# A change to a kernel

A Trainium2 kernel in raw Bass. Each change is traced through the code before it is run; then its result is given, and at the end why.

## The kernel

This version passes the check below. Parts that the changes do not touch are left out, as marked.

~~~python
from contextlib import ExitStack
import numpy as np
import concourse.bass as bass
from concourse import mybir
F32 = mybir.dt.float32
I32 = mybir.dt.int32
U32 = mybir.dt.uint32
BF16 = mybir.dt.bfloat16
ALU = mybir.AluOpType
ACT = mybir.ActivationFunctionType
AX = mybir.AxisListType
C = 128
T = 56
# ... lines 14 to 16 left out
PAIRS = H // 2
ROWS = 2 * T
KC = 125
KCH = KEYS // KC
SB = 3
SW = KEYS // SB
# ... lines 23 to 31 left out
HF = 16
NOPE = 32
ROPE = 32
RANK = 16
KD = RANK + ROPE
THETA = 100000.0
E = 8
I0 = 64
F1 = 512
FB = F1 // C
# ... lines 42 to 46 left out
    def sem(name):
        mine.append(nc.alloc_semaphore(ph + name))
        return mine[-1]
# ... lines 50 to 54 left out
def norm_phase(nc, res, src_gate, want_rms, ph):
    XT, XN, UPD = res["XT"], res["XN"], res["UPD"]
    tokens = res["tokens"]
    W, N = chunks_of(tokens)
    with ExitStack() as ctx:
        sem = phase_semaphores(nc, ctx, ph)
        sb = lambda n, s: ctx.enter_context(nc.sbuf_tensor(ph + n, s, F32))
# ... lines 62 to 81 left out
        def cols(n):
# ... lines 83 to 139 left out
        sem = phase_semaphores(nc, ctx, ph)
# ... lines 141 to 158 left out
            dve.tensor_copy(res["identb"][:, :], res["ident"][:, :]).then_inc(made, 1)
# ... lines 160 to 163 left out
def xattn_phase(nc, res, w, mask, ph):
    XN, UPD, B = res["XN"], res["UPD"], res["B"]
    tokens = res["tokens"]
    masked = mask is not None
    W, N = chunks_of(tokens)
    PARTS = SLOTS * 2 * DH
    DEPTH = PARTS + 2
    HALF = PAIRS // 2
    VD = 2 * DH + 1
    with ExitStack() as ctx:
        sem = phase_semaphores(nc, ctx, ph)
        sb = lambda n, s, d=F32: ctx.enter_context(nc.sbuf_tensor(ph + n, s, d))
        pb = lambda n, s: ctx.enter_context(nc.psum_tensor(ph + n, s, F32))
# ... lines 177 to 191 left out
        mx = sb("mx", [ROWS, PAIRS])
        mpart = sb("mpart", [ROWS, PAIRS, 2], BF16)
        pT = sb("pT", [KC, 2, KCH * ROWS])
# ... lines 195 to 236 left out
        s_done = sem("s_done")
        s_taken = sem("s_taken")
# ... lines 239 to 243 left out
        p_ready = sem("p_ready")
# ... lines 245 to 252 left out
        out_done = sem("out_done")
        out_taken = sem("out_taken")
# ... lines 255 to 328 left out
        def _(pool):
# ... lines 330 to 335 left out
            def split_keys(b):
                for u in range(SB):
                    cols = slice(u * SW, (u + 1) * SW)
# ... lines 339 to 376 left out
        def _(pe):
            def keys(b, s, u):
                pe.matmul(misc_ps[:, 0:SW], wk[:, :], ctxT[:, s, u * SW:(u + 1) * SW], start=True, stop=True).then_inc(k_done, 1)
            def taken_keys(b, u):
                pe.wait_ge(k32_ready, SB * b + u + 1)
            def values(s, u):
                for jj in range(VJ):
                    j = u * VJ + jj
                    mm = pe.matmul(misc_ps[0:KC, jj * C:(jj + 1) * C], ctxT[:, s, j * KC:(j + 1) * KC], wv[:, :], start=True, stop=True)
                mm.then_inc(v_done, 1)
            def sum_penalties(b):
                pe.wait_ge(pen0_ready, b + 1)
                for j in range(KCH):
                    mm = pe.matmul(misc_ps[:, 0:T], ones[0:KC, 0:C], pen0[:, j, :], start=(j == 0), stop=(j == KCH - 1))
                mm.then_inc(live_done, 1)
            def place_queries(b):
                if masked:
                    pe.wait_ge(qlive_ready, b + 1)
                for p in range(PAIRS):
                    for part in range(3):
                        x = qlive[:, part, :] if masked else qpart[:, part, bass.ds(b * T, T)]
                        mm = pe.matmul(misc_ps[0:PARTS, p * T:(p + 1) * T], res["qsel"][:, part, p, :], x, start=(part == 0), stop=(part == 2))
                mm.then_inc(qpack_done, 1)
            def turn_maxima(b, g):
                pe.wait_ge(mpart_ready, 2 * b + g + 1)
                for tt in range(HALF):
                    mm = pe.matmul(misc_ps[PARTS:DEPTH, tt * ROWS:(tt + 1) * ROWS], mpart[:, g * HALF + tt, :], res["identb"][0:ROWS, 0:ROWS], start=True, stop=True)
                mm.then_inc(mT_done, 1)
            def row_scores(i, s, t, first):
# ... lines 406 to 412 left out
                for k in range(SB):
                    mm = pe.matmul(score_ps[0:ROWS, k, 0:SW], qpack[0:PARTS, s, t, :, :].rearrange("x h q -> x (h q)"), kpack[0:PARTS, s, t, k * SW:(k + 1) * SW], start=True, stop=True)
                mm.then_inc(s_done, 1)
            def key_scores(b, s, t, first):
# ... lines 417 to 422 left out
                for k in range(SB):
# ... lines 424 to 426 left out
                    for jj in range(TB):
                        j = k * TB + jj
                        mm = pe.matmul(sT_ps[0:KC, k, jj * ROWS:(jj + 1) * ROWS], kpack[:, s, t, j * KC:(j + 1) * KC], qpack[:, s, t, :, :].rearrange("x h q -> x (h q)"),
                                       start=not masked, stop=(not masked or jj == TB - 1))
                mm.then_inc(t_done, 1)
            def weigh(b, s, t, first):
# ... lines 433 to 439 left out
                for j in range(KCH):
                    g = j % 4
                    mm = pe.matmul(pv_ps[32 * g:32 * g + 32, (t % HALF) * ROWS:(t % HALF + 1) * ROWS], vx[:, s, j, t, :], pT[:, t % 2, j * ROWS:(j + 1) * ROWS], start=(j < 4), stop=(j >= KCH - 4))
                mm.then_inc(pv_done, 1)
            def select(b):
                pe.wait_ge(pv_taken, 2 * b + 2)
                for t in range(PAIRS):
                    mm = pe.matmul(misc_ps[0:ROWS, t * VD:(t + 1) * VD], pv_sb[:, t // HALF, (t % HALF) * ROWS:(t % HALF + 1) * ROWS], res["groupsum"][:, :], start=True, stop=True)
                mm.then_inc(sel_done, 1)
            def turn(b):
                pe.wait_ge(onrm_ready, b + 1)
                pe.transpose(misc_ps[:, 0:ROWS], o_nrm[:, :, :].rearrange("r p d -> r (p d)"), res["ident"][0:ROWS, 0:ROWS]).then_inc(turn_done, 1)
            def project(b):
                pe.wait_ge(oT_ready, b + 1)
                pe.matmul(misc_ps[:, 0:T], wo[:, :], oT[:, 0:T], start=True, stop=False)
                pe.matmul(misc_ps[:, 0:T], wo[:, :], oT[:, T:ROWS], start=False, stop=True).then_inc(out_done, 1)
# ... lines 456 to 557 left out
        def _(act):
            def exps(b, t, first):
                n = PAIRS * b + t
                act.wait_ge(t_done, n + 1)
                if not (first and t < 2):
                    act.wait_ge(pv_done, n - 1)
                act.activation(pT[:, t % 2, :].rearrange("p (k w) -> p k w", k=SB), sT_ps[0:KC, :, 0:TB * ROWS], ACT.Exp).then_inc(p_ready, 1)
# ... lines 565 to 569 left out
            def take_values(b, s, u):
                act.wait_ge(v_done, SB * b + u + 1)
                act.activation(vx[:, s, u * VJ:(u + 1) * VJ, :, 0:2 * DH], misc_ps[0:KC, :].rearrange("k (j p d) -> k j p d", p=PAIRS, d=2 * DH), ACT.Copy).then_inc(v_ready, 1)
            def take_queries(b, s):
                act.wait_ge(qpack_done, b + 1)
                for hh in range(2):
                    act.activation(qpack[0:PARTS, s, :, hh, :], misc_ps[0:PARTS, 0:PAIRS * T].rearrange("x (p q) -> x p q", q=T), ACT.Copy, scale=res["slothead"][:, hh:hh + 1]).then_inc(qpack_ready, 1)
            def take_maxima(b, s, g):
                act.wait_ge(mT_done, 2 * b + g + 1)
                act.activation(qpack[PARTS:DEPTH, s, g * HALF:(g + 1) * HALF, :, :].rearrange("x p h q -> x (p h q)"), misc_ps[PARTS:DEPTH, 0:HALF * ROWS], ACT.Copy).then_inc(mT_ready, 1)
            def take_pv(b, half):
                act.wait_ge(pv_done, PAIRS * b + HALF * (half + 1))
                act.activation(pv_sb[:, half, :], pv_ps[:, 0:4 * ROWS], ACT.Copy).then_inc(pv_taken, 1)
            def take_turned(b):
                act.wait_ge(turn_done, b + 1)
                act.activation(oT[:, 0:T], misc_ps[:, 0:T], ACT.Identity, bias=bias[:, 3:4])
                act.activation(oT[:, T:ROWS], misc_ps[:, T:ROWS], ACT.Copy).then_inc(oT_ready, 1)
            def take_out(b):
                act.wait_ge(out_done, b + 1)
                act.activation(UPD[:, bass.ds(b * T, T)], misc_ps[:, 0:T], ACT.Identity, bias=bias[:, 2:3]).then_inc(out_taken, 1)
# ... lines 590 to 617 left out
            for n in range(N):
                cols = slice(n * W, (n + 1) * W)
                act.wait_ge(q32_ready, n + 1)
                act.activation(qpart[:, 0, cols], q32[:, cols], ACT.Copy).then_inc(q0_ready, 1)
                act.wait_ge(qrest_ready, n + 1)
                act.activation(qpart[:, 1, cols], q32[:, cols], ACT.Copy).then_inc(q1_ready, 1)
# ... lines 624 to 638 left out
        def _(dve):
            def take_scores(b, s, t):
                dve.wait_ge(s_done, PAIRS * b + t + 1)
                out3 = scratch[:, :].rearrange("r (k w) -> r k w", k=SB)
                if masked:
# ... lines 644 to 647 left out
                    dve.tensor_tensor_reduce(out3, score_ps[0:ROWS, :, 0:SW], m3, 1.0, -3.0e38, ALU.add, ALU.max, mx[:, t:t + 1]).then_inc(s_taken, 1)
                else:
                    dve.tensor_reduce(mx[:, t:t + 1], score_ps[0:ROWS, :, 0:SW], AX.XY, ALU.max).then_inc(s_taken, 1)
            def split_maxima(b, g):
                cols = slice(g * HALF, (g + 1) * HALF)
                n = 2 * b + g + 1
                dve.wait_ge(s_taken, PAIRS * b + (g + 1) * HALF)
                if masked:
                    dve.tensor_scalar(rowlive[:, :], mx[:, cols], MASKED / 2, None, ALU.is_gt).then_inc(rowlive_ready, 1)
                    dve.wait_ge(rowlive_ready, n)
                    dve.scalar_tensor_tensor(nmax[:, :], mx[:, cols], -1.0, rowlive[:, :], ALU.mult, ALU.mult).then_inc(nmax_ready, 1)
                    dve.wait_ge(nmax_ready, n)
                    dve.tensor_copy(mpart[:, cols, 0], nmax[:, :]).then_inc(nmax_step, 1)
                    dve.wait_ge(nmax_step, n)
                    dve.tensor_tensor(mpart[:, cols, 1], nmax[:, :], mpart[:, cols, 0], ALU.subtract).then_inc(mpart_ready, 1)
                else:
                    dve.tensor_scalar(mpart[:, cols, 0], mx[:, cols], -1.0, None, ALU.mult).then_inc(nmax_step, 1)
                    dve.wait_ge(nmax_step, n)
                    dve.scalar_tensor_tensor(mpart[:, cols, 1], mx[:, cols], -1.0, mpart[:, cols, 0], ALU.mult, ALU.subtract).then_inc(mpart_ready, 1)
            def split_keys(b, u, before):
                part = kpart[:, 0, u * SW:(u + 1) * SW]
                dve.wait_ge(k32_ready, SB * b + u + 1)
                if u == 0 and before is not None:
                    s, count = before
                    for half in range(2):
                        dve.wait_ge(kpack_dma[s][half], count)
                dve.tensor_copy(part, krest[:, u % 2, :]).then_inc(k0_ready, 1)
                dve.wait_ge(k0_ready, SB * b + u + 1)
                dve.tensor_tensor(krest[:, u % 2, :], krest[:, u % 2, :], part, ALU.subtract).then_inc(krest_ready, 1)
            def find_live(b):
# ... lines 678 to 682 left out
                dve.tensor_tensor(qlive[:, :, :], qpart[:, :, bass.ds(b * T, T)], live[:, :].unsqueeze(1).to_broadcast([C, 3, T]), ALU.mult).then_inc(qlive_ready, 1)
            def normalise(b):
                dve.wait_ge(sel_done, b + 1)
                sel = misc_ps[0:ROWS, 0:PAIRS * VD].rearrange("r (p d) -> r p d", d=VD)
                dve.reciprocal(rrow[:, :], sel[:, :, 2 * DH]).then_inc(recip_ready, 1)
                own = res["rowsel"][0:ROWS, :].unsqueeze(1).to_broadcast([ROWS, PAIRS, 2 * DH])
                dve.tensor_tensor(o_sel[:, :, :], sel[:, :, 0:2 * DH], own, ALU.mult).then_inc(osel_ready, 1)
                dve.wait_ge(recip_ready, b + 1)
                dve.wait_ge(osel_ready, b + 1)
                dve.tensor_tensor(o_nrm[:, :, :], o_sel[:, :, :], rrow[:, :].unsqueeze(2).to_broadcast([ROWS, PAIRS, 2 * DH]), ALU.mult).then_inc(onrm_ready, 1)
# ... lines 693 to 705 left out
            for n in range(N):
                dve.wait_ge(q_done, n + 1)
                cols = slice(n * W, (n + 1) * W)
                dve.tensor_scalar(q32[:, cols], misc_ps[:, 0:W], bias[:, 0:1], float(DH) ** -0.5, ALU.add, ALU.mult).then_inc(q32_ready, 1)
                dve.wait_ge(q0_ready, n + 1)
                dve.tensor_tensor(q32[:, cols], q32[:, cols], qpart[:, 0, cols], ALU.subtract).then_inc(qrest_ready, 1)
                dve.wait_ge(qrest_ready, n + 1)
                dve.wait_ge(q1_ready, n + 1)
                dve.tensor_tensor(qpart[:, 2, cols], q32[:, cols], qpart[:, 1, cols], ALU.subtract).then_inc(q2_ready, 1)
# ... lines 715 to 720 left out
def rms_phase(nc, res, src, dst, w, ph):
    W, N = chunks_of(res["tokens"])
    with ExitStack() as ctx:
        sem = phase_semaphores(nc, ctx, ph)
# ... lines 725 to 739 left out
        def _(act):
            for n in range(N):
                act.activation(sq[:, n, :], src[:, n * W:(n + 1) * W], ACT.Square).then_inc(sq_ready, 1)
# ... lines 743 to 746 left out
        def _(dve):
            for n in range(N):
                dve.wait_ge(sd_ready, n + 1)
                dve.reciprocal(sd[:, n, :], sd[:, n, :]).then_inc(rrms_ready, 1)
                dve.wait_ge(rrms_ready, n + 1)
                dve.scalar_tensor_tensor(dst[:, n * W:(n + 1) * W], src[:, n * W:(n + 1) * W], w, sd[:, n, :], ALU.mult, ALU.mult).then_inc(dst_ready, 1)
class Steps:
    def __init__(self, eng, sem):
        self.eng, self.sem, self.n = eng, sem, 0
    def __call__(self, ins):
        self.n += 1
        ins.then_inc(self.sem, 1)
        self.eng.wait_ge(self.sem, self.n)
# ... lines 760 to 768 left out
def moe_phase(nc, res, w, ph):
    HN, UPD = res["HN"], res["UPD"]
    tokens = res["tokens"]
    NT = tokens // ROWS
    W, N = chunks_of(tokens)
    G = E // 2 + 1
    units = [(n, q) for n in range(N) for q in range(G)]
    with ExitStack() as ctx:
        sem = phase_semaphores(nc, ctx, ph)
        sb = lambda n, s, d=F32: ctx.enter_context(nc.sbuf_tensor(ph + n, s, d))
        pb = lambda n, s: ctx.enter_context(nc.psum_tensor(ph + n, s, F32))
# ... lines 780 to 796 left out
        u_ps = pb("u_ps", [C, 2, 512])
# ... lines 798 to 820 left out
        def _(sp):
            for dst, src in weights:
                sp.dma_start(dst[tuple(slice(None) for _ in dst.shape)], src).then_inc(w_dma, 16)
        @block.tensor
        def _(pe):
            pe.wait_ge(w_dma, NW)
            for t in range(NT):
                mm = pe.matmul(r_ps[0:ROWS, t * E:(t + 1) * E], HN[:, t * ROWS:(t + 1) * ROWS], wgate[:, :], start=True, stop=True)
            mm.then_inc(logits_done, 1)
# ... lines 830 to 836 left out
            for k, (n, q) in enumerate(units):
# ... lines 838 to 842 left out
                pe.matmul(u_ps[0:m, k % 2, 0:W], wu[:, q, 0:m], x, start=True, stop=True).then_inc(g_done, 1)
                if k >= 2:
                    pe.wait_ge(hid_ready, k - 1)
                for tt in range(W // ROWS):
# ... lines 847 to 850 left out
                    mm = pe.transpose(c_ps[0:m, k % 2, tt * ROWS:(tt + 1) * ROWS], wide, res["ident"][0:ROWS, 0:ROWS])
                mm.then_inc(c_done, 1)
# ... lines 853 to 856 left out
        def _(pool):
            pool.wait_ge(comb_ready, 1)
            for t in range(NT):
                pool.tensor_copy(comb_wide[:, t, :].rearrange("r (e i) -> r e i", i=I0), comb[:, t, :].unsqueeze(2).to_broadcast([ROWS, E + 1, I0])).then_inc(wide_ready, 1)
        @block.scalar
        def _(act):
            act.wait_ge(max_off, 1)
            act.activation(probs[:, :, :], probs[:, :, :], ACT.Exp).then_inc(exp_ready, 1)
# ... lines 865 to 871 left out
        def _(dve):
# ... lines 873 to 878 left out
            dve.tensor_tensor(probs[:, :, :], probs[:, :, :], each(stat[:, :]), ALU.subtract).then_inc(max_off, 1)
            dve.wait_ge(exp_ready, 1)
            step(dve.tensor_reduce(stat[:, :], probs[:, :, :], AX.X, ALU.add))
            step(dve.reciprocal(stat[:, :], stat[:, :]))
            step(dve.tensor_tensor(probs[:, :, :], probs[:, :, :], each(stat[:, :]), ALU.mult))
            top_two(dve, step, probs[:, :, :], best[:, :, :], where[:, :, :], wheref[:, :, :], iota[:, :], one_hot[:, :, :, :])
            step(dve.tensor_tensor(stat[:, :], best[:, :, 0], best[:, :, 1], ALU.add))
            step(dve.reciprocal(stat[:, :], stat[:, :]))
            step(dve.tensor_tensor(one_hot[:, 0, :, :], one_hot[:, 0, :, :], one_hot[:, 1, :, :], ALU.add))
            step(dve.tensor_tensor(probs[:, :, :], probs[:, :, :], one_hot[:, 0, :, :], ALU.mult))
            step(dve.memset(comb[:, :, E:E + 1], 1.0))
            dve.tensor_tensor(comb[:, :, 0:E], probs[:, :, :], each(stat[:, :]), ALU.mult).then_inc(comb_ready, 1)
            def take(n):
                dve.wait_ge(y_done, (n + 1) * G)
                cols = slice(n * W, (n + 1) * W)
                dve.tensor_tensor(UPD[:, cols], UPD[:, cols], y_ps[:, 0:W], ALU.add).then_inc(y_taken, 1)
            for k, (n, q) in enumerate(units):
# ... lines 896 to 899 left out
                dve.tensor_tensor(hid[0:m, k % 2, :], sg[0:m, k % 2, :], u_ps[0:m, k % 2, 0:W], ALU.mult).then_inc(hu_ready, 1)
                dve.wait_ge(hu_ready, k + 1)
                dve.wait_ge(c_done, k + 1)
                dve.tensor_tensor(hid[0:m, k % 2, :], hid[0:m, k % 2, :], c_ps[0:m, k % 2, 0:W], ALU.mult).then_inc(hid_ready, 1)
# ... lines 904 to 906 left out
def expert_ffn_phase(nc, res, w, ph):
    XN, UPD = res["XN"], res["UPD"]
    tokens, B = res["tokens"], res["B"]
    W, N = chunks_of(tokens)
    BW = W // T
    with ExitStack() as ctx:
        sem = phase_semaphores(nc, ctx, ph)
        sb = lambda n, s, d=F32: ctx.enter_context(nc.sbuf_tensor(ph + n, s, d))
        pb = lambda n, s: ctx.enter_context(nc.psum_tensor(ph + n, s, F32))
# ... lines 916 to 928 left out
        wt = sb("wt", [B, 4])
# ... lines 930 to 947 left out
        hs_ready = sem("hs_ready")
# ... lines 949 to 955 left out
        def _(sp):
            for dst, src in small + [(w1, w["w1"]), (w2, w["w2"])]:
                sp.dma_start(dst[tuple(slice(None) for _ in dst.shape)], src).then_inc(w_dma, 16)
        def over_chunks(eng, chunk):
            chunk(0, True)
            if N > 1:
                with eng.Fori(1, N) as n:
                    chunk(n, False)
        @block.tensor
        def _(pe):
# ... lines 966 to 970 left out
            def up(n, e, first):
                x = XN[:, bass.ds(n * W, W)]
                for f in range(FB):
                    if not (first and e == 0):
                        pe.wait_ge(hs_ready, FB * (E * n + e - 1) + f + 1)
                    pe.matmul(h_ps[:, f, 0:W], w1[:, e, f * C:(f + 1) * C], x, start=True, stop=True).then_inc(h_done, 1)
            def down(n, e, first):
                pe.wait_ge(hs_ready, FB * (E * n + e) + FB)
                if not (first and e < 2):
                    pe.wait_ge(y_taken, E * n + e - 1)
                for f in range(FB):
                    mm = pe.matmul(y_ps[:, e % 2, 0:W], w2[:, e, f, :], hs[:, e % 2, f, :], start=(f == 0), stop=(f == FB - 1))
                mm.then_inc(y_done, 1)
            def chunk(n, first):
                for e in range(E):
# ... lines 986 to 988 left out
                    elif not first:
# ... lines 990 to 993 left out
        def _(act):
            act.wait_ge(diff_ready, 1)
            act.activation(wt[:, 0:1], wt[:, 0:1], ACT.Exp).then_inc(exp_ready, 1)
            act.wait_ge(w_dma, NW)
            def chunk(n, first):
                for e in range(E):
                    for f in range(FB):
# ... lines 1001 to 1003 left out
                        act.activation(hs[:, e % 2, f, :], h_ps[:, f, 0:W], ACT.Gelu, bias=b1[:, e, f:f + 1]).then_inc(hs_ready, 1)
            over_chunks(act, chunk)
        @block.vector
        def _(dve):
            step = Steps(dve, route)
            step(dve.memset(ones[:, :], 1.0))
            step(dve.memset(wt[:, :], 0.0))
            step(dve.tensor_reduce(pooled[:, :], XN[:, :].rearrange("c (b t) -> c b t", t=T), AX.X, ALU.add))
            dve.tensor_scalar(pooled[:, :], pooled[:, :], 1.0 / T, None, ALU.mult).then_inc(pooled_ready, 1)
# ... lines 1013 to 1015 left out
            top_two(dve, step, lg[:, :, :], best[:, :, :], where[:, :, :], wheref[:, :, :], iota[0:B, :], one_hot[:, :, :, :])
            dve.tensor_tensor(wt[:, 0:1], best[:, 0, 1:2], best[:, 0, 0:1], ALU.subtract).then_inc(diff_ready, 1)
            dve.wait_ge(exp_ready, 1)
            step(dve.tensor_scalar(wt[:, 1:2], wt[:, 0:1], 1.0, None, ALU.add))
            step(dve.reciprocal(wt[:, 2:3], wt[:, 1:2]))
            step(dve.tensor_tensor(wt[:, 3:4], wt[:, 0:1], wt[:, 2:3], ALU.mult))
            step(dve.tensor_scalar(comb[:, :], one_hot[:, 0, 0, :], wt[:, 2:3], None, ALU.mult))
            step(dve.scalar_tensor_tensor(comb[:, :], one_hot[:, 1, 0, :], wt[:, 3:4], comb[:, :], ALU.mult, ALU.add))
            dve.tensor_tensor(diag[:, :, :], comb[:, :].unsqueeze(2).to_broadcast([B, E, B]), res["ident"][0:B, 0:B].unsqueeze(1).to_broadcast([B, E, B]), ALU.mult).then_inc(diag_ready, 1)
            dve.wait_ge(spread, 1)
            dve.tensor_copy(cw[:, :, :], r_ps[:, 0:E * B].rearrange("c (e b) -> c e b", b=B)).then_inc(cw_ready, 1)
            dve.wait_ge(cw_ready, 1)
            def chunk(n, first):
                cols = bass.ds(n * W, W)
                for e in range(E):
                    k = E * n + e
                    dve.wait_ge(y_done, k + 1)
                    weight = cw[:, e, bass.ds(n * BW, BW)].unsqueeze(2).to_broadcast([C, BW, T])
                    y3 = y_ps[:, e % 2, 0:W].rearrange("c (b t) -> c b t", t=T)
                    dst = UPD[:, cols] if e == 0 else part[:, e % 2, :]
                    if e >= 2:
                        dve.wait_ge(added, (E - 1) * n + e - 2)
                    dve.scalar_tensor_tensor(dst.rearrange("c (b t) -> c b t", t=T), y3, b2[:, e:e + 1], weight, ALU.add, ALU.mult).then_inc(y_taken, 1)
                    dve.wait_ge(y_taken, k + 1)
                    if e:
                        if e >= 2:
                            dve.wait_ge(added, (E - 1) * n + e - 1)
                        dve.tensor_tensor(UPD[:, cols], UPD[:, cols], part[:, e % 2, :], ALU.add).then_inc(added, 1)
            over_chunks(dve, chunk)
def store_phase(nc, res, gate, out, ph):
    XT, UPD = res["XT"], res["UPD"]
    W, N = chunks_of(res["tokens"])
    with ExitStack() as ctx:
        sem = phase_semaphores(nc, ctx, ph)
        x_ready = sem("x_ready")
        stored = sem("stored")
        block = ctx.enter_context(nc.Block())
        @block.vector
        def _(dve):
            for n in range(N):
                cols = slice(n * W, (n + 1) * W)
                dve.scalar_tensor_tensor(XT[:, cols], UPD[:, cols], gate, XT[:, cols], ALU.mult, ALU.add).then_inc(x_ready, 1)
        @block.sync
        def _(sp):
            for n in range(N):
                sp.wait_ge(x_ready, n + 1)
                sp.dma_start(out[:, n * W:(n + 1) * W], XT[:, n * W:(n + 1) * W]).then_inc(stored, 16)
            sp.wait_ge(stored, 16 * N)
# ... lines 1064 to 1070 stand in the diff
        pb = lambda n, s: ctx.enter_context(nc.psum_tensor(ph + n, s, F32))
        wcos = sb("wcos", [C, PAIRS + 1, C])
        wsin = sb("wsin", [C, PAIRS + 1, C])
        wqn = sb("wqn", [2 * NOPE, PAIRS, C])
        wkvb = sb("wkvb", [2 * NOPE, PAIRS, 2 * RANK])
        wo = sb("wo", [2 * NOPE, PAIRS, C])
        wlat = sb("wlat", [C, 2 * RANK])
        tabs = sb("tabs", [C, 2, T])
        causal = sb("causal", [C, T])
        latsel = sb("latsel", [ROWS, 2 * RANK])
        wout = sb("wout", [C, 2, C])
        hs2 = sb("hs2", [C, 2, 2, 2, T])
        tc_ = sb("tc", [C, 2, 4, ROWS])
        ts_ = sb("ts", [C, 2, 4, ROWS])
        tck = sb("tck", [C, ROWS])
# ... lines 1086 to 1092 stand in the diff
        pT = sb("pT", [ROWS, 2, PAIRS * C])
        uT = sb("uT", [C, 2, 2 * ROWS])
        proj_ps = pb("proj_ps", [C, 4, 512])
        key_ps = pb("key_ps", [C, 512])
        s_ps = pb("s_ps", [C, 2, 512])
        u_ps = pb("u_ps", [C, 512])
        w_dma = sem("w_dma")
# ... lines 1100 to 1105 stand in the diff
        rot_a = sem("rot_a")
        rot_b = sem("rot_b")
        q_ready = sem("q_ready")
        rot_k = sem("rot_k")
# ... lines 1110 to 1116 stand in the diff
        sum_ready = sem("sum_ready")
        rec_ready = sem("rec_ready")
        p_ready = sem("p_ready")
        pT_done = sem("pT_done")
        pT_ready = sem("pT_ready")
        u_done = sem("u_done")
        u_ready = sem("u_ready")
        out_done = sem("out_done")
        out_taken = sem("out_taken")
        block = ctx.enter_context(nc.Block())
# ... lines 1127 to 1142 stand in the diff
                sp.dma_start(dst[tuple(slice(None) for _ in dst.shape)], src).then_inc(w_dma, 16)
        @block.gpsimd
        def _(pool):
# ... lines 1146 to 1172 stand in the diff
            for p in range(PAIRS):
                pe.matmul(key_ps[:, p * 2 * RANK:(p + 1) * 2 * RANK], wqn[:, p, :], wkvb[:, p, :], start=True, stop=True)
            for p in range(PAIRS):
                g = 32 * (p % 4)
# ... lines 1177 to 1358 stand in the diff
    ang = np.outer(np.arange(T, dtype=f32), freqs).astype(f32)
    cos, sin = np.cos(ang).T, np.sin(ang).T
    tabs = np.zeros((C, 2, T), f32)
    for base in (0, 64):
        tabs[base:base + RANK, 0] = 1.0
        tabs[base + RANK:base + KD, 0] = np.repeat(cos, 2, axis=0)
        tabs[base + RANK:base + KD:2, 1] = -sin
        tabs[base + RANK + 1:base + KD:2, 1] = sin
    causal = np.zeros((C, T), f32)
    for base in (0, 64):
        causal[base:base + T] = np.where(np.tril(np.ones((T, T), bool)), 0.0, -1.0e30)
    r = np.arange(ROWS)
    latsel = (r[:, None] // T == np.arange(2 * RANK)[None, :] // RANK).astype(f32)
    return {"tabs": tabs, "causal": causal, "latsel": latsel}
def lay_out_self_attention(Wq, Wkva, Wkvb, Wo):
    D = NOPE + ROPE
    q = Wq.reshape(C, PAIRS, 2, D)
    swap = np.arange(ROPE) ^ 1
    z = lambda *s: np.zeros(s, np.float32)
    wcos, wsin = z(C, PAIRS + 1, 2, 64), z(C, PAIRS + 1, 2, 64)
    wcos[:, :PAIRS, :, RANK:KD] = q[..., NOPE:]
    wsin[:, :PAIRS, :, RANK:KD] = q[..., NOPE:][..., swap]
    wcos[:, PAIRS, :, 0:KD] = Wkva[:, None, :]
    wsin[:, PAIRS, :, RANK:KD] = Wkva[:, None, RANK:][..., swap]
    wqn = q[..., :NOPE].transpose(2, 3, 1, 0).reshape(2 * NOPE, PAIRS, C)
    kvb = Wkvb.reshape(RANK, PAIRS, 2, NOPE)
    wkvb = z(2, NOPE, PAIRS, 2, RANK)
    for h in range(2):
        wkvb[h, :, :, h, :] = kvb[:, :, h, :].transpose(2, 1, 0)
    wo = Wo.reshape(PAIRS, 2, D, C)[:, :, :NOPE].transpose(1, 2, 0, 3).reshape(2 * NOPE, PAIRS, C)
    lat = Wkva[:, :RANK]
    c = np.ascontiguousarray
    return {"wcos": c(wcos.reshape(C, PAIRS + 1, C)), "wsin": c(wsin.reshape(C, PAIRS + 1, C)), "wqn": c(wqn), "wkvb": c(wkvb.reshape(2 * NOPE, PAIRS, 2 * RANK)),
            "wo0": c(wo), "wlat": c(np.concatenate([lat, lat], 1))}
def constants_xattn():
    c = np.arange(C)
    d = np.arange(2 * DH)
    rowsel = ((c[:, None] // T == d[None, :] // DH) & (c[:, None] < ROWS)).astype(np.float32)
    groupsum = (c[:, None] % 32 == np.arange(2 * DH + 1)[None, :]).astype(np.float32)
    x = np.arange(SLOTS * 2 * DH)
    part = np.array(Q_PART)[x // (2 * DH)]
    qsel = (part[None, None, None, :] == np.arange(3)[None, :, None, None]) & (
        c[:, None, None, None] == np.arange(PAIRS)[None, None, :, None] * 2 * DH + (x % (2 * DH))[None, None, None, :])
    slothead = (x[:, None] // DH % 2 == np.arange(2)[None, :]).astype(np.float32)
    return {"ident": np.eye(C, dtype=np.float32), "rowsel": rowsel, "groupsum": groupsum, "slothead": slothead, "qsel": qsel.astype(np.float32)}
def lay_out_experts0(Wg, Wu, Wd, sWg, sWu, sWd):
    z = np.zeros((C, I0), np.float32)
    pair = lambda a: a.reshape(E // 2, 2, C, I0).transpose(2, 0, 1, 3).reshape(C, E // 2, C)
# ... lines 1407 to 1409 left out
def build_program(nc, aps, out, B):
    tokens = B * T
    with ExitStack() as ctx:
        sb = lambda n, s: ctx.enter_context(nc.sbuf_tensor(n, s, F32))
        res = {"B": B, "tokens": tokens}
        for name, shape in (("XT", [C, tokens]), ("XN", [C, tokens]), ("UPD", [C, tokens]), ("HN", [C, tokens]), ("gates", [C, 4]), ("avg", [C, C]), ("eps", [C, 1]),
                            ("ident", [C, C]), ("slothead", [SLOTS * 2 * DH, 2]), ("rowsel", [C, 2 * DH]), ("groupsum", [C, 2 * DH + 1]), ("rmsw", [C, 2])):
            res[name] = sb(name, shape)
        res["identb"] = ctx.enter_context(nc.sbuf_tensor("identb", [C, C], BF16))
        res["qsel"] = ctx.enter_context(nc.sbuf_tensor("qsel", [C, 3, PAIRS, SLOTS * 2 * DH], BF16))
# ... lines 1420 to 1423 left out
        norm_phase(nc, res, gate(0), (res["rmsw"][:, 0:1], res["HN"]), "p3_")
        self_attention_phase(nc, res, aps, "p4_")
        rms_phase(nc, res, res["UPD"], res["HN"], res["rmsw"][:, 1:2], "p5_")
# ... lines 1427 to 1432 left out
def lay_out(a):
    c = np.ascontiguousarray
    a = {k: np.asarray(v) for k, v in a.items()}
    B = a["x"].shape[0]
# ... lines 1437 to 1460 left out
def kernel(**inputs):
# ... lines 1462 to 1464 left out
    B = arrays["ctxT"].shape[0]
# ... lines 1466 to 1471 left out
~~~

## The check

Each version is built for the chip and then run in the instruction-level simulator with its race detector on. The run must end, and the outputs must be finite and agree with the reference within bounds. A version can fail by a data race, a semaphore race, a deadlock, NaN or inf, wrong values, a read of memory that it has not written, or a refusal by the build. The simulator fills memory that was never written with NaN and refuses most reads of bytes that still belong to an earlier tile.

## Change 1, to the kernel above

~~~diff
--- before.py
+++ after.py
@@ -1064,7 +1064,6 @@
 def self_attention_phase(nc, res, w, ph):
     XN, HN, UPD = res["XN"], res["HN"], res["UPD"]
     NT = res["B"] // 2
-    Q = 2 * NOPE + 2 * ROPE
     with ExitStack() as ctx:
         sem = phase_semaphores(nc, ctx, ph)
         sb = lambda n, s, d=F32: ctx.enter_context(nc.sbuf_tensor(ph + n, s, d))
@@ -1086,7 +1085,8 @@
         tsk = sb("tsk", [C, ROWS])
         qp = sb("qp", [C, 2, PAIRS, ROWS + 8])
         kblk = sb("kblk", [C, 2, 2, ROWS])
-        latb = sb("latb", [ROWS, 3, 2, 2 * RANK])
+        causalb = sb("causalb", [C, T], BF16)
+        latb = sb("latb", [ROWS, 2, 2, 2 * RANK])
         s_sb = sb("s_sb", [C, 2, HF * T])
         mx = sb("mx", [C, 2, HF])
         rs = sb("rs", [C, 2, HF])
@@ -1100,6 +1100,7 @@
         zeroed = sem("zeroed")
         fold_done = sem("fold_done")
         folded = sem("folded")
+        causal_ready = sem("causal_ready")
         hs_ready = sem("hs_ready")
         proj_done = sem("proj_done")
         key_done = sem("key_done")
@@ -1110,7 +1111,6 @@
         lat_ready = sem("lat_ready")
         k_ready = sem("k_ready")
         s_done = sem("s_done")
-        s_taken = sem("s_taken")
         mx_ready = sem("mx_ready")
         sub_ready = sem("sub_ready")
         e_ready = sem("e_ready")
@@ -1127,16 +1127,22 @@
         weights = [(wcos, w["wcos"]), (wsin, w["wsin"]), (wqn, w["wqn"]), (wkvb, w["wkvb"]), (wo, w["wo0"]),
                    (wlat, w["wlat"]), (tabs, w["tabs"]), (causal, w["causal"]), (latsel, w["latsel"])]
         NW = 16 * len(weights)
-        def over_tiles(eng, tile):
+        def over_slots(eng, slot):
             for i in range(min(2, NT // 2)):
-                tile(i, 0)
-                tile(i, 1)
+                slot(i, 0)
+                slot(i, 1)
             if NT > 4:
                 with eng.Fori(2, NT // 2) as i:
-                    tile(i, 0)
-                    tile(i, 1)
-        def first(i):
-            return isinstance(i, int) and i == 0
+                    slot(i, 0)
+                    slot(i, 1)
+            slot(NT // 2, 0)
+            slot(NT // 2, 1)
+            slot(NT // 2 + 1, 0)
+        def exists(n):
+            return not isinstance(n, int) or 0 <= n < NT
+        def wait(eng, sem, value):
+            if not isinstance(value, int) or value > 0:
+                eng.wait_ge(sem, value)
         @block.sync
         def _(sp):
             for dst, src in weights:
@@ -1146,27 +1152,29 @@
             pool.memset(qp[:, :, :, :], 0.0).then_inc(zeroed, 1)
             pool.memset(kblk[:, :, :, :], 0.0).then_inc(zeroed, 1)
             pool.wait_ge(zeroed, 2)
-            def tile(i, s):
-                n = 2 * i + s
-                if not first(i):
-                    pool.wait_ge(key_done, n - 1)
-                src = HN[:, bass.ds(n * ROWS, ROWS)].rearrange("c (b t) -> c b t", t=T)
-                for twice in range(2):
-                    ins = pool.tensor_copy(hs2[:, s, :, twice, :], src)
-                ins.then_inc(hs_ready, 1)
-                pool.wait_ge(rot_k, 2 * n + 2)
-                if not first(i):
-                    pool.wait_ge(s_done, n - 1)
-                for b in range(2):
-                    for hh in range(2):
-                        half = slice(64 * hh, 64 * hh + 64)
-                        pool.tensor_tensor(kblk[half, s, b, hh * T:hh * T + T], tck[half, b * T:b * T + T], tsk[half, b * T:b * T + T], ALU.add).then_inc(k_ready, 1)
-                pool.wait_ge(k_ready, 4 * n + 4)
-                for half in range(2):
-                    pool.wait_ge(rot_b, 2 * n + half + 1)
-                    g = 4 * (1 - half)
-                    pool.tensor_tensor(qp[:, s, g:g + 4, 0:ROWS], tc_[:, half, :, :], ts_[:, half, :, :], ALU.add).then_inc(q_ready, 1)
-            over_tiles(pool, tile)
+            def add_queries(m, s, half):
+                pool.wait_ge(rot_b, 2 * m + half + 1)
+                g = 4 * (1 - half)
+                pool.tensor_tensor(qp[:, s, g:g + 4, 0:ROWS], tc_[:, half, :, :], ts_[:, half, :, :], ALU.add).then_inc(q_ready, 1)
+            def slot(i, s):
+                m = 2 * i + s
+                if exists(m):
+                    pool.wait_ge(rot_k, 2 * m + 2)
+                    wait(pool, s_done, m - 1)
+                    wait(pool, q_ready, 2 * m)
+                    for b in range(2):
+                        for hh in range(2):
+                            half = slice(64 * hh, 64 * hh + 64)
+                            pool.tensor_tensor(kblk[half, s, b, hh * T:hh * T + T], tck[half, b * T:b * T + T], tsk[half, b * T:b * T + T], ALU.add).then_inc(k_ready, 1)
+                    pool.wait_ge(k_ready, 4 * m + 4)
+                    add_queries(m, s, 0)
+                if exists(m - 2):
+                    s3 = s_sb[:, s, :].rearrange("q (h t) -> q h t", t=T)
+                    pool.wait_ge(rec_ready, m - 1)
+                    pool.tensor_tensor(s3, s3, rs[:, s, :].unsqueeze(2).to_broadcast([C, HF, T]), ALU.mult).then_inc(p_ready, 1)
+                if exists(m):
+                    add_queries(m, s, 1)
+            over_slots(pool, slot)
         @block.tensor
         def _(pe):
             pe.wait_ge(w_dma, NW)
@@ -1177,182 +1185,134 @@
                 mm = pe.matmul(u_ps[g:g + 32, (p // 4) * C:(p // 4 + 1) * C], wkvb[:, p, :], wo[:, p, :], start=True, stop=True)
             mm.then_inc(fold_done, 1)
             pe.wait_ge(folded, 2)
-            def turn(i, s):
-                n = 2 * i + s
-                pe.wait_ge(p_ready, n + 1)
-                for p in range(PAIRS):
-                    mm = pe.transpose(proj_ps[0:ROWS, p // 4, (p % 4) * C:(p % 4 + 1) * C], s_sb[:, s, p * ROWS:(p + 1) * ROWS], res["ident"][:, :])
-                mm.then_inc(pT_done, 1)
-            def project(i, s, turned):
-                n = 2 * i + s
-                tokens = HN[:, bass.ds(n * ROWS, ROWS)]
-                for half in range(2):
-                    if not (first(i) and s == 0):
-                        pe.wait_ge(rot_b, 2 * n - 1 + half)
-                    if half == 1 and turned is not None:
-                        pe.wait_ge(pT_ready, turned + 1)
-                    bank = 2 * (1 - half)
-                    for k, wt in enumerate((wcos, wsin)):
-                        for pp in range(4):
-                            mm = pe.matmul(proj_ps[:, bank + k, pp * ROWS:(pp + 1) * ROWS], wt[:, 4 * (1 - half) + pp, :], tokens, start=True, stop=True)
-                    mm.then_inc(proj_done, 1)
-                    if half == 0:
-                        pe.wait_ge(hs_ready, n + 1)
-                        if not (first(i) and s == 0):
-                            pe.wait_ge(lat_ready, 2 * n)
-                        for k, wt in enumerate((wcos, wsin)):
-                            pe.matmul(key_ps[:, k * ROWS:(k + 1) * ROWS], wt[:, PAIRS, :], tokens, start=True, stop=True)
-                        for b in range(2):
-                            mm = pe.matmul(key_ps[0:ROWS, 256 + b * 2 * RANK:256 + (b + 1) * 2 * RANK], hs2[:, s, b, :, :].rearrange("c a t -> c (a t)"), wlat[:, :], start=True, stop=True)
-                        mm.then_inc(key_done, 1)
-            def scores(i, s):
-                n = 2 * i + s
+            pe.wait_ge(causal_ready, 1)
+            def scores(n, s):
                 pe.wait_ge(q_ready, 2 * n + 2)
                 pe.wait_ge(k_ready, 4 * n + 4)
-                if not (first(i) and s == 0):
-                    pe.wait_ge(s_taken, n)
-                for p in range(PAIRS):
+                wait(pe, sub_ready, n)
+                for k in range(2):
+                    pe.matmul(s_ps[:, k, 0:8 * T].rearrange("q (h t) -> q h t", t=T), res["identb"][:, :], causalb[:, :].unsqueeze(1).to_broadcast([C, 8, T]), start=True, stop=False)
+                    for p in range(4 * k, 4 * k + 4):
+                        for b in range(2):
+                            mm = pe.matmul(s_ps[64 * b:64 * b + 64, k, (p % 4) * ROWS:(p % 4 + 1) * ROWS], qp[:, s, p, b * T:b * T + 64], kblk[:, s, b, :], start=False, stop=(p % 4 == 3))
+                mm.then_inc(s_done, 1)
+            def project(m, half):
+                bank = 2 * (1 - half)
+                tokens = HN[:, bass.ds(m * ROWS, ROWS)]
+                for k, wt in enumerate((wcos, wsin)):
+                    for pp in range(4):
+                        mm = pe.matmul(proj_ps[:, bank + k, pp * ROWS:(pp + 1) * ROWS], wt[:, bank * 2 + pp, :], tokens, start=True, stop=True)
+                mm.then_inc(proj_done, 1)
+            def slot(i, s):
+                m = 2 * i + s
+                if exists(m - 2):
+                    scores(m - 2, s)
+                if exists(m):
+                    wait(pe, rot_b, 2 * m - 1)
+                    project(m, 0)
+                    wait(pe, rot_k, 2 * m)
+                wait(pe, lat_ready, 2 * (m - 2))
+                if exists(m):
+                    for k, wt in enumerate((wcos, wsin)):
+                        mm = pe.matmul(key_ps[:, k * ROWS:(k + 1) * ROWS], wt[:, PAIRS, :], HN[:, bass.ds(m * ROWS, ROWS)], start=True, stop=True)
+                if exists(m - 2):
+                    pe.wait_ge(hs_ready, m - 1)
                     for b in range(2):
-                        mm = pe.matmul(s_ps[64 * b:64 * b + 64, p // 4, (p % 4) * ROWS:(p % 4 + 1) * ROWS], qp[:, s, p, b * T:b * T + 64], kblk[:, s, b, :], start=True, stop=True)
-                mm.then_inc(s_done, 1)
-            def finish(i, s, lat):
-                n = 2 * i + s
-                pe.wait_ge(pT_ready, n + 1)
-                if not (first(i) and s == 0):
-                    pe.wait_ge(out_taken, n)
-                for pg in range(2):
-                    for b in range(2):
-                        for g in range(4):
-                            p = 4 * pg + g
-                            mm = pe.matmul(u_ps[32 * g:32 * g + 32, pg * ROWS + b * T:pg * ROWS + b * T + T], latb[:, s, b, :], pT[:, s, p * C + 64 * b:p * C + 64 * b + T], start=True, stop=True)
-                mm.then_inc(u_done, 1)
-                pe.wait_ge(u_ready, n + 1)
-                for pg in range(2):
-                    mm = pe.matmul(u_ps[:, 256:256 + ROWS], wout[:, pg, :], uT[:, s, pg * ROWS:(pg + 1) * ROWS], start=(pg == 0), stop=(pg == 1))
-                mm.then_inc(out_done, 1)
-            def tile(i, s):
-                if not first(i):
-                    turn(i - 1, s)
-                project(i, s, None if first(i) else 2 * (i - 1) + s)
-                if s == 1:
-                    scores(i, 0)
-                elif not first(i):
-                    scores(i - 1, 1)
-                if not first(i):
-                    finish(i - 1, s, None)
-            over_tiles(pe, tile)
-            i = NT // 2 - 1
-            turn(i, 0)
-            scores(i, 1)
-            finish(i, 0, None)
-            turn(i, 1)
-            finish(i, 1, None)
+                        mm = pe.matmul(key_ps[0:ROWS, 256 + b * 2 * RANK:256 + (b + 1) * 2 * RANK], hs2[:, s, b, :, :].rearrange("c a t -> c (a t)"), wlat[:, :], start=True, stop=True)
+                if exists(m) or exists(m - 2):
+                    mm.then_inc(key_done, 1)
+                if exists(m - 1):
+                    pe.wait_ge(rot_b, 2 * m)
+                if exists(m - 3):
+                    pe.wait_ge(p_ready, m - 2)
+                    for p in range(PAIRS):
+                        mm = pe.transpose(proj_ps[0:ROWS, p // 4, (p % 4) * C:(p % 4 + 1) * C], s_sb[:, 1 - s, p * ROWS:(p + 1) * ROWS], res["ident"][:, :])
+                    mm.then_inc(pT_done, 1)
+                    pe.wait_ge(pT_ready, m - 2)
+                if exists(m):
+                    project(m, 1)
+                if exists(m - 3):
+                    pe.wait_ge(lat_ready, 2 * (m - 2))
+                    wait(pe, out_taken, m - 3)
+                    for pg in range(2):
+                        for b in range(2):
+                            for g in range(4):
+                                p = 4 * pg + g
+                                mm = pe.matmul(u_ps[32 * g:32 * g + 32, pg * ROWS + b * T:pg * ROWS + b * T + T], latb[:, 1 - s, b, :], pT[:, 1 - s, p * C + 64 * b:p * C + 64 * b + T], start=True, stop=True)
+                    mm.then_inc(u_done, 1)
+                    pe.wait_ge(u_ready, m - 2)
+                    for pg in range(2):
+                        mm = pe.matmul(u_ps[:, 256:256 + ROWS], wout[:, pg, :], uT[:, 1 - s, pg * ROWS:(pg + 1) * ROWS], start=(pg == 0), stop=(pg == 1))
+                    mm.then_inc(out_done, 1)
+            over_slots(pe, slot)
         @block.scalar
         def _(act):
-            def exps(i, s):
-                n = 2 * i + s
-                act.wait_ge(sub_ready, n + 1)
-                act.activation(s_sb[:, s, :], s_sb[:, s, :], ACT.Exp, scale=float(NOPE + ROPE) ** -0.5).then_inc(e_ready, 1)
-            def take_turned(i, s):
-                n = 2 * i + s
-                act.wait_ge(pT_done, n + 1)
-                if not first(i):
-                    act.wait_ge(u_done, n - 1)
-                act.activation(pT[:, s, :].rearrange("r (k w) -> r k w", k=2), proj_ps[0:ROWS, 0:2, :], ACT.Copy).then_inc(pT_ready, 1)
-            def take_u(i, s):
-                n = 2 * i + s
-                act.wait_ge(u_done, n + 1)
-                if not first(i):
-                    act.wait_ge(out_done, n - 1)
-                act.activation(uT[:, s, :], u_ps[:, 0:2 * ROWS], ACT.Copy).then_inc(u_ready, 1)
-            def tile(i, s):
-                if not first(i):
-                    take_turned(i - 1, s)
-                if s == 1:
-                    exps(i, 0)
-                elif not first(i):
-                    exps(i - 1, 1)
-                if not first(i):
-                    take_u(i - 1, s)
-            over_tiles(act, tile)
-            i = NT // 2 - 1
-            take_turned(i, 0)
-            exps(i, 1)
-            take_u(i, 0)
-            take_turned(i, 1)
-            take_u(i, 1)
+            def slot(i, s):
+                m = 2 * i + s
+                if exists(m - 2):
+                    act.wait_ge(sub_ready, m - 1)
+                    act.activation(s_sb[:, s, :], s_sb[:, s, :], ACT.Exp, scale=float(NOPE + ROPE) ** -0.5).then_inc(e_ready, 1)
+                if exists(m - 3):
+                    act.wait_ge(pT_done, m - 2)
+                    act.activation(pT[:, 1 - s, :].rearrange("r (k w) -> r k w", k=2), proj_ps[0:ROWS, 0:2, :], ACT.Copy).then_inc(pT_ready, 1)
+                if exists(m - 1):
+                    for b in range(2):
+                        src = HN[:, bass.ds((m - 1) * ROWS + b * T, T)]
+                        ins = act.activation(hs2[:, 1 - s, b, :, :], src.unsqueeze(1).to_broadcast([C, 2, T]), ACT.Copy)
+                    ins.then_inc(hs_ready, 1)
+                if exists(m - 3):
+                    act.wait_ge(u_done, m - 2)
+                    act.activation(uT[:, 1 - s, :], u_ps[:, 0:2 * ROWS], ACT.Copy).then_inc(u_ready, 1)
+            over_slots(act, slot)
         @block.vector
         def _(dve):
             dve.wait_ge(w_dma, NW)
+            dve.tensor_copy(causalb[:, :], causal[:, :]).then_inc(causal_ready, 1)
             dve.wait_ge(fold_done, 1)
             dve.tensor_copy(wcos[:, 0:PAIRS, :].rearrange("c p (h x) -> c p h x", h=2)[:, :, :, 0:RANK], key_ps[:, 0:PAIRS * 2 * RANK].rearrange("c (p h r) -> c p h r", h=2, r=RANK)).then_inc(folded, 1)
             dve.tensor_copy(wout[:, :, :], u_ps[:, 0:2 * C].rearrange("x (g c) -> x g c", c=C)).then_inc(folded, 1)
             def table(k, reps):
                 return tabs[:, k, :].unsqueeze(1).to_broadcast([C, reps, T])
-            def rotate(i, s, half):
-                n = 2 * i + s
-                dve.wait_ge(proj_done, 2 * n + half + 1)
-                if not (first(i) and s == 0):
-                    dve.wait_ge(q_ready, 2 * n - 1 + half)
+            def rotate(m, half):
+                dve.wait_ge(proj_done, 2 * m + half + 1)
+                wait(dve, q_ready, 2 * m - 1 + half)
                 for k, (dst, done) in enumerate(((tc_, rot_a), (ts_, rot_b))):
                     src = proj_ps[:, 2 * (1 - half) + k, 0:4 * ROWS].rearrange("c (m t) -> c m t", t=T)
                     dve.tensor_tensor(dst[:, half, :, :].rearrange("c p (b t) -> c (p b) t", t=T), src, table(k, 8), ALU.mult).then_inc(done, 1)
-            def keys(i, s):
-                n = 2 * i + s
-                dve.wait_ge(key_done, n + 1)
-                if not (first(i) and s == 0):
-                    dve.wait_ge(k_ready, 4 * n)
-                for k, dst in enumerate((tck, tsk)):
-                    src = key_ps[:, k * ROWS:(k + 1) * ROWS].rearrange("c (b t) -> c b t", t=T)
-                    dve.tensor_tensor(dst[:, :].rearrange("c (b t) -> c b t", t=T), src, table(k, 2), ALU.mult).then_inc(rot_k, 1)
-                if not first(i):
-                    dve.wait_ge(u_done, n - 1)
-                for b in range(2):
-                    dve.tensor_tensor(latb[:, s, b, :], key_ps[0:ROWS, 256 + b * 2 * RANK:256 + (b + 1) * 2 * RANK], latsel[:, :], ALU.mult).then_inc(lat_ready, 1)
-            def softmax_front(i, s):
-                n = 2 * i + s
+            def slot(i, s):
+                m = 2 * i + s
                 s3 = s_sb[:, s, :].rearrange("q (h t) -> q h t", t=T)
-                dve.wait_ge(s_done, n + 1)
-                if not first(i):
-                    dve.wait_ge(pT_done, n - 1)
-                dve.tensor_tensor(s_sb[:, s, :].rearrange("q (k h t) -> q k h t", k=2, t=T), s_ps[:, :, 0:4 * ROWS].rearrange("q k (h t) -> q k h t", t=T),
-                                  causal[:, :].unsqueeze(1).unsqueeze(1).to_broadcast([C, 2, 8, T]), ALU.add).then_inc(s_taken, 1)
-                dve.wait_ge(s_taken, n + 1)
-                dve.tensor_reduce(mx[:, s, :], s3, AX.X, ALU.max).then_inc(mx_ready, 1)
-                dve.wait_ge(mx_ready, n + 1)
-                dve.tensor_tensor(s3, s3, mx[:, s, :].unsqueeze(2).to_broadcast([C, HF, T]), ALU.subtract).then_inc(sub_ready, 1)
-            def softmax_back(i, s):
-                n = 2 * i + s
-                s3 = s_sb[:, s, :].rearrange("q (h t) -> q h t", t=T)
-                dve.wait_ge(e_ready, n + 1)
-                dve.tensor_reduce(rs[:, s, :], s3, AX.X, ALU.add).then_inc(sum_ready, 1)
-                dve.wait_ge(sum_ready, n + 1)
-                dve.reciprocal(rs[:, s, :], rs[:, s, :]).then_inc(rec_ready, 1)
-                dve.wait_ge(rec_ready, n + 1)
-                dve.tensor_tensor(s3, s3, rs[:, s, :].unsqueeze(2).to_broadcast([C, HF, T]), ALU.mult).then_inc(p_ready, 1)
-            def take_out(i, s):
-                n = 2 * i + s
-                dve.wait_ge(out_done, n + 1)
-                cols = bass.ds(n * ROWS, ROWS)
-                dve.tensor_tensor(UPD[:, cols], u_ps[:, 256:256 + ROWS], XN[:, cols], ALU.add).then_inc(out_taken, 1)
-            def tile(i, s):
-                rotate(i, s, 0)
-                keys(i, s)
-                rotate(i, s, 1)
-                if s == 1:
-                    softmax_front(i, 0)
-                    softmax_back(i, 0)
-                elif not first(i):
-                    softmax_front(i - 1, 1)
-                    softmax_back(i - 1, 1)
-                if not first(i):
-                    take_out(i - 1, s)
-            over_tiles(dve, tile)
-            i = NT // 2 - 1
-            softmax_front(i, 1)
-            softmax_back(i, 1)
-            take_out(i, 0)
-            take_out(i, 1)
+                if exists(m - 2):
+                    dve.wait_ge(s_done, m - 1)
+                    dve.tensor_reduce(mx[:, s, :].rearrange("q (k h) -> q k h", k=2), s_ps[:, :, 0:4 * ROWS].rearrange("q k (h t) -> q k h t", t=T), AX.X, ALU.max).then_inc(mx_ready, 1)
+                    wait(dve, pT_done, m - 3)
+                    dve.wait_ge(mx_ready, m - 1)
+                    dve.tensor_tensor(s_sb[:, s, :].rearrange("q (k h t) -> q k h t", k=2, t=T), s_ps[:, :, 0:4 * ROWS].rearrange("q k (h t) -> q k h t", t=T),
+                                      mx[:, s, :].rearrange("q (k h) -> q k h", k=2).unsqueeze(3).to_broadcast([C, 2, 8, T]), ALU.subtract).then_inc(sub_ready, 1)
+                if exists(m):
+                    rotate(m, 0)
+                if exists(m) or exists(m - 2):
+                    dve.wait_ge(key_done, m + 1)
+                if exists(m):
+                    wait(dve, k_ready, 4 * m)
+                    for k, dst in enumerate((tck, tsk)):
+                        src = key_ps[:, k * ROWS:(k + 1) * ROWS].rearrange("c (b t) -> c b t", t=T)
+                        dve.tensor_tensor(dst[:, :].rearrange("c (b t) -> c b t", t=T), src, table(k, 2), ALU.mult).then_inc(rot_k, 1)
+                if exists(m - 2):
+                    wait(dve, u_done, m - 3)
+                    for b in range(2):
+                        dve.tensor_tensor(latb[:, s, b, :], key_ps[0:ROWS, 256 + b * 2 * RANK:256 + (b + 1) * 2 * RANK], latsel[:, :], ALU.mult).then_inc(lat_ready, 1)
+                    dve.wait_ge(e_ready, m - 1)
+                    dve.tensor_reduce(rs[:, s, :], s3, AX.X, ALU.add).then_inc(sum_ready, 1)
+                    dve.wait_ge(sum_ready, m - 1)
+                    dve.reciprocal(rs[:, s, :], rs[:, s, :]).then_inc(rec_ready, 1)
+                if exists(m):
+                    rotate(m, 1)
+                if exists(m - 3):
+                    dve.wait_ge(out_done, m - 2)
+                    cols = bass.ds((m - 3) * ROWS, ROWS)
+                    dve.tensor_tensor(UPD[:, cols], u_ps[:, 256:256 + ROWS], XN[:, cols], ALU.add).then_inc(out_taken, 1)
+            over_slots(dve, slot)
 def constants_self_attention():
     f32 = np.float32
     freqs = (f32(1.0) / f32(THETA) ** (np.arange(0, ROPE * 1, 2, dtype=f32) / f32(ROPE))).astype(f32)
~~~

### Trace

1. Hunks in order.
- `Q` goes.
- `causalb` [C,T] BF16 is added, and `latb` shrinks from three slots to two.
- `causal_ready` is added and `s_taken` goes.
- `over_tiles`/`first` become `over_slots`/`exists`/`wait`.
- Pool loses the `hs2` copies and gains the softmax multiply on `s_sb`.
- PE runs `scores(m-2)`, `project(m,·)`, latent matmuls for m-2 and finish for m-3. The causal mask is now a matmul into `s_ps`.
- - ACT gains the `hs2` copies and loses the `u_done` wait before the `pT` copy and the `out_done` wait.
- DVE makes `causalb`, reduces `s_ps` directly, and subtracts from PSUM.

2. Slots. With NT=8: static i=0,1 give m=0..3, the loop gives m=4..7, and the tail gives m=8,9,10 (NT..NT+2). In the loop m is an expression, so `exists` returns True; the smallest m-3 there is 1 and the largest m is 7, all real tiles. Tile 7: projected at m=7, scored at 9, finished at 10. Every tile gets each stage once.

3. Mask matmul. For each k, `res["identb"]` by `causalb` broadcast to [C,8,T] writes 448 columns of bank k over 128 partitions, `start=True, stop=False`. The eight score matmuls follow with `start=False`, on partitions 64b..64b+63 and columns (p%4)*112.. up to 448. Could an accumulating matmul meet a clear bit? The Trainium skill's PSUM page says a first-flag matmul clears its bank on the quadrants written and sets the bits it writes; all four quadrants and all 448 columns are covered, and bank 1's start cannot touch bank 0. Both mask operands are BF16. Products are 0·(-1e30) and 1·(-1e30), both finite. The stop falls at p%4==3 for each b. Rows 56..63 of each b's 64 get causal 0 and finite scores: for b=0 they come from `qp` columns 56..63, which add_queries wrote, and for b=1 from columns 112..119, which were zeroed.

4. Who writes the mask operands? `causalb` comes from DVE after `w_dma`, and PE waits `causal_ready` 1. `identb` is made by the `tensor_copy(res["identb"]...)` of an earlier phase; its call is among left-out lines, but xattn already uses it. Space: `causalb` adds 112 bytes, `latb` gives back 256. The footprint does not grow.

5. `s_ps` reuse. PE waits `sub_ready` ≥ n before scoring tile n. DVE reads `s_ps` in the reduce and in the subtract; it waits `mx_ready` m-1 before the subtract, so `sub_ready` implies both reads are over. Tile 0 needs no wait. The subtract has one PSUM input and one SBUF input, which is legal.

6. `s_sb`, `mx`, `rs`. At m=6, DVE overwrites `s_sb[:,0]` with tile 4. Its last reader was tile 2's transpose, count 3; the line `wait(dve, pT_done, m - 3)` asks 3. `rs` was read by Pool for tile 2 before `p_ready` 3, which PE awaited before those transposes, so the same wait covers `rs`. The `mx` reduce runs before that wait, but only DVE reads `mx`, and DVE's own wait on `e_ready` 3 at m=4 follows tile 2's subtract. Pool multiplies after `rec_ready` m-1; the sum had completed through `sum_ready`.

7. `proj_ps`. Project(m,0) writes banks 2,3 after `rot_b` 2m-1, the count that rotate(m-1,0) reaches. Transposes into banks 0,1 follow `rot_b` 2m, then `pT_ready` m-2 comes before project(m,1). Weight index `bank * 2 + pp` is 4..7 and then 0..3, as before. At m=NT+1 there is no `rot_b` wait, but slot NT already waited 2NT.

8. `key_ps`, one bank, the riskiest for collision. Slot m's first write follows `rot_k` 2m (tile m-1) and `lat_ready` 2(m-2) (tile m-3). Slot 1: `rot_k` 2. Slot 2: `rot_k` 4. Slot 3: `rot_k` 6, `lat_ready` 2. What of slot NT, where the `rot_k` wait is skipped? With NT=8, `lat_ready` 12 is tile 5's pair, issued in DVE slot 7 after tile 7's `rot_k` instructions on that in-order queue. That orders it. Only NT=2 would leave slot 2 with no wait (value 0), an exposed read of tile 1's keys; B is not printed, though the Fori branch speaks for larger batches. `key_done` rises once per slot for 0..NT+1, matching DVE's m+1.

9. `hs2` now comes from ACT: at slot m tile m-1 goes into 1-s. Its previous content, tile m-3, was read by PE in slot m-1, whose last matmul raised `key_done` to m; DVE waited that in slot m-1 before the subtract that raises `sub_ready` m-1, and ACT waits the latter for exp(m-2). At m=NT the exp exists as well. PE waits `hs_ready` m-1 for tile m-2, the right count.

10. Removed ACT waits. `pT[:,1-s]` for tile m-3 overwrites tile m-5, read before `u_done` m-4, which ACT itself waited in slot m-2's `uT` copy. `uT` tile m-5 was read before `out_done` m-4; DVE then raised `out_taken` m-4, and PE waited `out_taken` m-3 before raising `u_done` m-2, which ACT awaits. Ordered.

11. `latb` with two slots: tile m-2 replaces m-4, last read at `u_done` m-3, the value DVE waits. `u_ps`: the next u matmuls wait `out_taken` m-3, and the out matmul waits `u_ready`.

12. Pool. `kblk` and `qp` slot s were last read by scores(m-2), `s_done` m-1, waited. `tck` reuse: DVE waits `k_ready` 4m. `tc_` halves: `q_ready` 2m-1 and 2m equal add_queries(m-1) halves 0 and 1. The multiply's operands are all SBUF, within what GpSimd may touch.

13. Does a cycle exist in one slot? PE scores(m-2) needs Pool slot m-2. DVE front needs those scores and `pT_done` from PE slot m-1. PE project(m,0) needs DVE slot m-1; its key matmuls need DVE and ACT slot m-1. Pool's keys need DVE `rot_k` of slot m. DVE `e_ready` needs ACT exp, first in ACT's slot. Pool's multiply needs `rec_ready`, before rotate(m,1) on DVE. PE transposes need `p_ready` m-2 from Pool slot m-1. rotate(m,1) needs project(m,1), which needs ACT's `pT` copy. Take_out needs ACT's `u` copy, after the `hs2` copies, which wait on nothing further. No edge points back. At m=NT+2, `lat_ready` 2NT and `p_ready` NT come from slot NT+1, so the tail drains.

14. Semaphore races: each semaphore but `w_dma` is raised by one engine in queue order with monotone counts, and `w_dma` is waited for only at its full total `NW`; `exists` makes waits and increments agree at both ends.

15. Weighing: no fault was met for NT of at least 4. The riskiest new access is the latent matmul into `key_ps` at slot NT without `rot_k`, closed by `wait(pe, lat_ready, 2 * (m - 2))`. The remaining doubt is an unseen small batch. The forecast is that the version will pass.

Verdict before the run: it passes the check (chance of passing: 88 in 100).

### Result

The version passed the check.

## Why change 1 passed

A near version failed with a data race:

~~~text
PsumBankConflict: PSUM bank conflict (core 0): PE WRITE(p4_proj_ps) and the earlier DVE READ(p4_proj_ps) both use PSUM bank 0, partitions 0-31, and nothing orders them: the earlier instruction is DVE instruction #1622 and engine PE is only synchronized with DVE instructions through #1621.
Prior Instruction I-4913 : DVE TensorTensor wait:S[p4_q_ready]>=R[DVE_tmp_4884] out=[dt.float32@p4_tc_set+448:[[896, 128], [1, 448]]] in=[dt.float32@p4_proj_ps_set:[[2048, 128], [1, 448]], dt.float32@p4_tabs_set:[[112, 128], [0, 8], [1, 56]]] op=AluOpType.mult  update:S[p4_rot_a]++1
[cut]
~~~

From that version to this one:

~~~diff
--- before.py
+++ after.py
@@ -1222,6 +1222,6 @@
                 if exists(m) or exists(m - 2):
                     mm.then_inc(key_done, 1)
-                if exists(m):
-                    wait(pe, rot_b, 2 * m)
+                if exists(m - 1):
+                    pe.wait_ge(rot_b, 2 * m)
                 if exists(m - 3):
                     pe.wait_ge(p_ready, m - 2)
~~~

The most fragile place is slot m = NT, the first where a tile is finished and none is projected. PE still transposes tile NT-3 there, into `proj_ps[0:ROWS, p // 4, ...]`, banks 0 and 1. Those banks are what `rotate(m, 1)` reads on DVE (`2 * (1 - half) + k` with half 1), last for tile NT-1.

The line that keeps it right is `if exists(m - 1): pe.wait_ge(rot_b, 2 * m)`. At m = NT it asks 2·NT, the count reached only when `rotate(NT - 1, 1)` is done. The near version guarded with `exists(m)`, false there, so the wait vanished.

No other PE wait covers it. `p_ready` NT-2 follows `rec_ready`, which DVE raises before `rotate(NT - 1, 1)`; `lat_ready` 2(NT-2) is earlier still.

The message fits: PE WRITE against DVE READ of `p4_proj_ps`, bank 0, the reader writing `p4_tc_set+448` (half 1) and raising `p4_rot_a`. PE was synchronised through #1621 while the read is #1622. The message does not print the PE instruction; the slot-NT transpose is likely.

The deciding rule is the PSUM page's: TensorE and VectorE must not touch one bank and quadrant at once. The order comes from the code's semaphores.

On a chip. No chip run of this version is shown, and a pass in the simulator leaves that open.

The trace in hindsight. Step 7 decided it: "Transposes into banks 0,1 follow `rot_b` 2m" and "slot NT already waited 2NT". That is the wait whose loss breaks the near version, though the step did not quote the `exists(m - 1)` guard, and step 15 ranked `key_ps` as riskier.

Step 4 rested on left-out lines for the `identb` call; the clean run settles that in the simulator. Step 8's small-batch doubt is settled for this check: the blamed DVE read waits on a register value, so it sits in the Fori loop, which runs only for NT > 4. NT = 2 is not run.

To carry over. When a software pipeline's drain slots are guarded by `exists`, check that each wait's guard holds in every slot where the access it protects still runs, or that an earlier or another wait already covers that access there, above all in the first slot after the producer's last tile.
